# A change to a kernel

A Trainium2 kernel in Tile. Each change is traced through the code before it is run; then its result is given, and at the end why.

## The inputs

From the reference program:

~~~python
kernel_name = 'mk_conv_preact_d4_conv_nhwc256_4b056c'
~~~

The reference program's inputs, by name, type and shape:

~~~text
x: float32 [16, 64, 64, 256]
L0_conv_embeddings: float32 [256, 1024]
L1_conv_Wf: float32 [256, 32]
L1_conv_bf: float32 [32]
L1_conv_Wg: float32 [256, 32]
L1_conv_bg: float32 [32]
L1_conv_Wh: float32 [256, 256]
L1_conv_bh: float32 [256]
L2_conv_w1: float32 [256]
L2_conv_b1: float32 [1]
L2_conv_w2: float32 [256]
L2_conv_b2: float32 [1]
L2_conv_w3: float32 [256]
L2_conv_b3: float32 [1]
L3_conv_w_qkv: float32 [256, 384]
L3_conv_w_out: float32 [128, 256]
L3_conv_b_out: float32 [256]
L3_conv_gamma: float32 [256]
L3_conv_beta: float32 [256]
~~~

## The kernel

This version passes the check below. Parts that the changes do not touch are left out, as marked.

~~~python
import heapq
from contextlib import ExitStack
import concourse.bass as bass
import concourse.tile as tile
from concourse import bass_isa, mybir
from concourse._compat import with_exitstack
from concourse.masks import make_identity
F32 = mybir.dt.float32
BF16 = mybir.dt.bfloat16
U32 = mybir.dt.uint32
AF = mybir.ActivationFunctionType
ALU = mybir.AluOpType
AX = mybir.AxisListType
P = 128
C = 256
NK = C // P
TOK = 4096
NT = TOK // P
CH = 4
NCHUNK = NT // CH
CW = CH * P
G = 32
GC = C // G
ROW = 64
CODES = 1024
CK = 32
HEADS = 4
DH = 32
URGENT = 3000
LAG1, LEN1 = 0.06, 0.7
LAGR = 0.03
# ... lines 32 to 37 stand in the diff
    tc: tile.TileContext,
    x, xT, emb, emb_rows, wf, bf, wg, bg, wh, bh,
    w1, b1, w2, b2, w3, b3,
    w_qkv, w_out, b_out, gamma, beta,
    out,
):
    nc = tc.nc
    nb = x.shape[0]
    ctx.enter_context(nc.allow_non_contiguous_dma(reason="small weight vectors"))
# ... lines 47 to 53 stand in the diff
    wts = ctx.enter_context(tc.tile_pool(name="wts", bufs=1))
    small = ctx.enter_context(tc.tile_pool(name="small", bufs=2))
    dram = ctx.enter_context(tc.tile_pool(name="dram", bufs=2, space=bass.MemoryType.DRAM))
    ps_m = ctx.enter_context(tc.tile_pool(name="ps_m", bufs=4, space=bass.MemoryType.PSUM))
    ps_w = ctx.enter_context(tc.tile_pool(name="ps_w", bufs=2, space=bass.MemoryType.PSUM))
    def bank(name):
        return ps_m.tile([P, 512], F32, tag="pm", name=name)
    def wide(name):
        return ps_w.tile([P, 1024], F32, tag="pw", name=name)
    ident = const.tile([P, P], F32, name="ident")
    make_identity(nc, ident)
    def blocks(name, size, value):
        t = const.tile([P, P], F32, name=name)
# ... lines 67 to 70 left out
            out=v, in_=v, compare_op=ALU.is_ge, fill=0.0, base=0,
            pattern=[[-size, n], [0, size]], channel_multiplier=1,
        )
        nc.gpsimd.affine_select(
            out=v, in_=v, compare_op=ALU.is_ge, fill=0.0, base=size - 1,
            pattern=[[size, n], [0, size]], channel_multiplier=-1,
# ... lines 77 to 84 stand in the diff
    neg_mat = s1p.tile([P, P], F32, tag="t4", name="neg_mat", bufs=5)
    nc.vector.memset(neg_mat, -1.0)
    neg32 = const.tile([P, 32], F32, name="neg32")
    nc.vector.memset(neg32, -1.0)
    half = const.tile([P, 1], F32, name="half")
# ... lines 90 to 95 stand in the diff
    ones3 = const.tile([P, P], BF16, name="ones3")
    nc.gpsimd.memset(ones3, 0.0)
    nc.gpsimd.memset(ones3[0:PARTS, :], 1.0)
    below = const.tile([P, PARTS - 1], F32, name="below")
    nc.gpsimd.memset(below, 1.0)
    nc.gpsimd.affine_select(
# ... lines 102 to 104 left out
    def row_tile(name):
        t = const.tile([P, 2, C], BF16, name=name)
        nc.gpsimd.memset(t, 0.0)
        return t
    h_row, qv_row, x_row = row_tile("h_row"), row_tile("qv_row"), row_tile("x_row")
    def put_row(dst, v, weight, tag, plus=None):
        v3 = small.tile([P, NK, PARTS], F32, tag="v3", name=f"v3_{tag}")
        nc.scalar.copy(v3, v.unsqueeze(2).to_broadcast([P, NK, PARTS]))
        pb = bank(f"prow_{tag}")
        weight(pb[:PARTS, :C], v3, plus)
        row = small.tile([PARTS, C], F32, tag="prow", name=f"row_{tag}", bufs=1)
        nc.scalar.copy(row, pb[:PARTS, :C])
        for n in range(PARTS - 1):
            top = small.tile([PARTS, C], BF16, tag="ptop", name=f"top_{tag}_{n}", bufs=1)
            nc.gpsimd.tensor_copy(top, row)
            off = small.tile([PARTS, C], F32, tag="poff", name=f"off_{tag}_{n}", bufs=1)
            nc.gpsimd.tensor_tensor(off, top, below[0:PARTS, n : n + 1].to_broadcast([PARTS, C]), ALU.mult)
            nc.gpsimd.tensor_tensor(row, row, off, ALU.subtract)
        nc.gpsimd.tensor_copy(dst[0:PARTS, :, :], row.unsqueeze(1).to_broadcast([PARTS, 2, C]))
    def by_weight(w):
        def make(out, v3, plus):
            for k in range(NK):
                nc.tensor.matmul(
                    out, lhsT=v3[:, k, :], rhs=w[:, k, :], start=(k == 0), stop=(plus is None and k == NK - 1),
                    skip_group_check=True,
                )
            for k in range(NK if plus is not None else 0):
                nc.tensor.matmul(
                    out[:, k * P : (k + 1) * P], lhsT=plus[:, k, :], rhs=ident, start=False, stop=(k == NK - 1),
# ... lines 134 to 136 left out
    def by_identity(out, v3, plus):
        for k in range(NK):
            nc.tensor.matmul(out[:, k * P : (k + 1) * P], lhsT=v3[:, k, :], rhs=ident, start=True, stop=True)
    e_raw = s2p.tile([P, NK, CODES], F32, tag="x0b", name="e_raw", bufs=2)
    nc.sync.dma_start(out=e_raw, in_=emb.rearrange("(k p) n -> p k n", p=P))
    e2 = const.tile([P, NK, CODES], F32, name="e2")
    nc.scalar.mul(e2, e_raw, 2.0)
    e_sq = s2p.tile([P, NK, CODES], F32, tag="x2b", name="e_sq", bufs=2)
    nc.vector.tensor_tensor(e_sq, e_raw, e_raw, ALU.mult)
    ne2 = const.tile([P, CODES], F32, name="ne2")
    for hf in range(2):
        pe = bank(f"pe_{hf}")
# ... lines 149 to 158 left out
    gam = s3p.tile([P, C], F32, tag="v2", name="gam", bufs=4)
    nc.scalar.dma_start(out=gam, in_=gamma.rearrange("(o n) -> o n", o=1).to_broadcast([P, C]))
    def centred(src, name):
        t = const.tile([P, 2, C], F32, name=name)
        nc.scalar.dma_start(out=t[:, 0, :], in_=src)
        m = small.tile([P, 1], F32, tag="cen", name=f"cen_{name}")
        nc.vector.tensor_reduce(m, t[:, 0, :], AX.X, ALU.add)
        nc.vector.tensor_scalar(m, m, -1.0 / C, None, ALU.mult)
        nc.vector.tensor_scalar(t[:, 0, :], t[:, 0, :], m, None, ALU.add)
        nc.vector.tensor_tensor(t[:, 1, :], t[:, 0, :], gam, ALU.mult)
        return t
    wo2 = centred(w_out, "wo2")
    bo2 = centred(b_out.rearrange("(o n) -> o n", o=1).to_broadcast([P, C]), "bo2")
    nc.vector.tensor_scalar(bo2, bo2, float(DH ** 0.5 / HEADS), None, ALU.mult)
    bfg = const.tile([P, 1], F32, name="bfg")
    for n, v in enumerate((bf, bf, bg, bg)):
        nc.scalar.dma_start(out=bfg[n * CK : (n + 1) * CK, :], in_=v.rearrange("(n o) -> n o", o=1))
    bh3 = const.tile([P, NK, PARTS], F32, name="bh3")
    for n in range(PARTS):
        nc.scalar.dma_start(out=bh3[:, :, n], in_=bh.rearrange("(k p) -> p k", p=P))
    one = const.tile([P, 1], F32, name="one")
    nc.vector.memset(one, 1.0)
    bet = const.tile([P, NK], F32, name="bet")
    nc.scalar.dma_start(out=bet, in_=beta.rearrange("(k p) -> p k", p=P))
    wrow_raw = const.tile([P, NK, 4], F32, name="wrow_raw")
    for n, w in enumerate((w1, w2, w3)):
        nc.scalar.dma_start(out=wrow_raw[:, :, n : n + 1], in_=w.rearrange("(k p o) -> p k o", p=P, o=1))
    wrow_n = const.tile([P, NK, P], F32, name="wrow_n")
    nc.vector.memset(wrow_n, 0.0)
    brow = const.tile([P, 1], F32, name="brow")
    nc.vector.memset(brow, 0.0)
    for n, bias in enumerate((b1, b2, b3)):
        for j in range(4):
            col = 32 * j + n
            nc.scalar.dma_start(out=brow[col : col + 1, :], in_=bias.rearrange("(n o) -> n o", o=1))
    attn = []
    for n in range(2):
        t = const.tile([P, CH, P], F32, name=f"attn_{n}")
        nc.vector.memset(t, 0.0)
        attn.append(t)
    m8s = []
    for n in range(4):
        t = const.tile([P, 8], F32, name=f"m8_{n}")
        nc.vector.memset(t, 3.0e38)
        m8s.append(t)
    def stats_tile(kind, name):
        return small.tile([P, NK, NCHUNK, 6], F32, tag=f"gn_st{kind}", name=name, bufs=1)
    def chunk_stats(st, xt, ch):
        for k in range(NK):
            nc.vector.bn_stats(st[:, k, ch, :], xt[:, k, :])
    def gn_finish(st, kind, b):
        tag = f"{kind}_{b}"
        mv = small.tile([P, NK, 2], F32, tag="gn_mv", name=f"mv_{tag}")
        for k in range(NK):
            nc.vector.bn_aggr(mv[:, k, :], st[:, k, :, :].rearrange("p c s -> p (c s)"))
# ... lines 214 to 220 stand in the diff
        nc.tensor.matmul(pv[:, 0:NK], lhsT=gmat, rhs=mv[:, :, 1], start=True, stop=False)
        nc.tensor.matmul(pv[:, 0:NK], lhsT=gmat, rhs=d2, start=False, stop=True)
# ... lines 223 to 229 stand in the diff
        return scale, nmean, nbias
    def scaled(t, scale, engine):
        for k in range(NK):
            v = t[:, k]
            if engine is nc.scalar:
                nc.scalar.activation(v, v, AF.Copy, scale=scale[:, k : k + 1])
            else:
                engine.tensor_scalar(v, v, scale[:, k : k + 1], None, ALU.mult)
    norm0 = {}
    def stats0(b):
# ... lines 240 to 242 left out
        for ch in range(NCHUNK):
            xt = xb.tile([P, NK, CW], F32, tag="xb", name=f"xs_{tag}_{ch}")
            nc.sync.dma_start(out=xt, in_=src[:, :, ch * CW : (ch + 1) * CW])
            chunk_stats(st, xt, ch)
            yield 1.5
        with tc.high_priority(offset=URGENT):
            norm0[b] = gn_finish(st, "n0", b)
        yield 2
    x1_d, norm1 = {}, {}
    def stage1(b):
        tag = f"s1_{b}"
        scale, _, nbias = norm0.pop(b)
        src = xT[b].rearrange("(k p) n -> p k n", p=P)
        tok = x[b].rearrange("(t p) c -> p t c", p=P)
        xt, xc, xn, nx2, pxt = {}, {}, {}, {}, {}
        def load(ch):
            xt[ch] = xa.tile([P, NK, CW], F32, tag="xa", name=f"xt_{tag}_{ch}")
            nc.sync.dma_start(out=xt[ch], in_=src[:, :, ch * CW : (ch + 1) * CW])
        def tokens(ch):
            xc[ch] = s1p.tile([P, CH, C], F32, tag="xc", name=f"xc_{tag}_{ch}")
            nc.sync.dma_start(out=xc[ch], in_=tok[:, ch * CH : (ch + 1) * CH, :])
        def norm(ch):
            xn[ch] = s1p.tile([P, NK, CW], F32, tag="xn", name=f"xn_{tag}_{ch}")
            sq = s1p.tile([P, NK, CW], F32, tag="t4", name=f"sq_{tag}_{ch}", bufs=5)
            for k in range(NK):
                nc.scalar.activation(
                    xn[ch][:, k, :], xt[ch][:, k, :], AF.Identity, bias=nbias[:, k : k + 1], scale=scale[:, k : k + 1]
                )
                nc.scalar.activation(
                    sq[:, k, :], xt[ch][:, k, :], AF.Square, bias=nbias[:, k : k + 1], scale=scale[:, k : k + 1]
                )
            px = bank(f"px_{tag}_{ch}")
            for t in range(CH):
                for k in range(NK):
                    nc.tensor.matmul(
                        px[32 * t : 32 * t + 32, :P], lhsT=neg32, rhs=sq[:, k, t * P : (t + 1) * P],
                        start=(k == 0), stop=(k == NK - 1),
                    )
            xrow = small.tile([P, P], F32, tag="xrow", name=f"xrow_{tag}_{ch}", bufs=1)
            nc.scalar.copy(xrow, px[:, :P])
            pxt[ch] = bank(f"pxt_{tag}_{ch}")
            nc.tensor.transpose(pxt[ch][:, :P], xrow, ident)
        def norm_rows(ch):
            px = pxt.pop(ch)
            nx2[ch] = small.tile([P, CH], F32, tag="x2", name=f"nx2_{tag}_{ch}")
            nc.vector.tensor_copy(nx2[ch], px[:, :P].rearrange("p (t n) -> p t n", n=32)[:, :, 0])
        st1 = stats_tile(1, f"st1_{tag}")
        x1_d[b] = []
        def back(ch):
            for k in range(NK):
                pt = bank(f"pt_{tag}_{ch}_{k}")
                for t in range(CH):
                    nc.tensor.transpose(
                        pt[:, t * P : (t + 1) * P], xc[ch][:, t, k * P : (k + 1) * P], ident
                    )
# ... lines 298 to 304 stand in the diff
        norm(0)
        norm_rows(0)
        tokens(0)
        yield 4
        for ch in range(NCHUNK):
            for t in range(CH):
                T = ch * CH + t
                nn = s1p.tile([P, CODES], F32, tag="t4", name=f"nn_{tag}_{T}", bufs=5)
                nc.scalar.activation(nn, ne2, AF.Identity, bias=nx2[ch][:, t : t + 1])
                pd = wide(f"pd_{tag}_{T}")
                for hf in range(2):
                    cols = slice(hf * 512, (hf + 1) * 512)
                    for k in range(NK):
                        nc.tensor.matmul(
                            pd[:, cols], lhsT=xn[ch][:, k, t * P : (t + 1) * P], rhs=e2[:, k, cols],
                            start=(k == 0), stop=(k == NK - 1),
                        )
                nd = s1p.tile([P, CODES], F32, tag="t4", name=f"nd_{tag}_{T}", bufs=5)
                m8 = m8s[T % 4]
                nc.vector.tensor_tensor_reduce(
                    out=nd, in0=pd, in1=nn, scale=1.0, scalar=-3.0e38, op0=ALU.add, op1=ALU.max,
                    accum_out=m8[:, 0:1],
                )
                i8 = small.tile([P, 8], U32, tag="i8", name=f"i8_{tag}_{T}", bufs=4)
                nc.vector.max_index(i8, m8, nd)
                nc.gpsimd.indirect_dma_start(
                    out=xc[ch][:, t, :], out_offset=None,
                    in_=emb_rows, in_offset=bass.IndirectOffsetOnAxis(ap=i8[:, 0:1], axis=0),
                    compute_op=ALU.add,
                )
                yield 4
                if t == 1:
                    if ch + 1 < NCHUNK:
                        norm(ch + 1)
                        yield 2
                if t == 2:
                    if ch + 1 < NCHUNK:
                        norm_rows(ch + 1)
# ... lines 343 to 348 stand in the diff
                        load(ch + 2)
        back(NCHUNK - 1)
        with tc.high_priority(offset=URGENT):
            norm1[b] = gn_finish(st1, "n1", b)
        yield 3
    x2_d, norm2 = {}, {}
    def layer1(b):
        tag = f"l1_{b}"
        scale, nmean, _ = norm1.pop(b)
        x1 = x1_d.pop(b)
        wfg_n = wts.tile([P, NK, 2 * CK], F32, tag="wfg_n", name=f"wfg_{tag}")
        load_wfg(wfg_n)
        wh_n = wts.tile([P, NK, C], F32, tag="wh_n", name=f"wh_{tag}")
        nc.sync.dma_start(out=wh_n, in_=wh.rearrange("(k p) n -> p k n", p=P))
        xt = {}
        def load(ch):
            xt[ch] = xm.tile([P, NK, CW], F32, tag="xm", name=f"xt_{tag}_{ch}")
            nc.sync.dma_start(out=xt[ch], in_=x1[ch])
        load(0)
        load(1)
        with tc.high_priority(offset=URGENT):
            scaled(wfg_n, scale, nc.scalar)
            scaled(wh_n, scale, nc.vector)
            pb = bank(f"pb_{tag}")
            for n in range(4):
                for k in range(NK):
                    nc.tensor.matmul(
                        pb[n * CK : (n + 1) * CK, 0:1], lhsT=wfg_n[:, k, (n // 2) * CK : (n // 2 + 1) * CK],
                        rhs=nmean[:, k : k + 1], start=(k == 0), stop=(k == NK - 1),
                    )
            bfg_n = small.tile([P, 1], F32, tag="bfg_n", name=f"bfg_{tag}")
            nc.scalar.activation(bfg_n, pb[:, 0:1], AF.Identity, bias=bfg)
            put_row(h_row, nmean, by_weight(wh_n), f"h_{tag}", plus=bh3)
        yield 5
        hs = {}
        st2 = stats_tile(2, f"st2_{tag}")
        def attend(ch):
            X = xt[ch]
            pfg = bank(f"pfg_{tag}_{ch}")
            HW = CW // 2
            for k in range(NK):
                for n in range(4):
                    nc.tensor.matmul(
                        pfg[n * CK : (n + 1) * CK, :HW], lhsT=wfg_n[:, k, (n // 2) * CK : (n // 2 + 1) * CK],
                        rhs=X[:, k, (n % 2) * HW : (n % 2 + 1) * HW], start=(k == 0), stop=(k == NK - 1),
                    )
            fg = s1p.tile([2 * CK, 2, HW], F32, tag="t4", name=f"fg_{tag}_{ch}", bufs=5)
            for n in range(2):
                part = slice(2 * n * CK, 2 * (n + 1) * CK)
                nc.scalar.activation(fg[:, n, :], pfg[part, :HW], AF.Identity, bias=bfg_n[part, :])
            ph = wide(f"ph_{tag}_{ch}").rearrange("p (t c) -> p t c", c=C)
            for t in range(CH):
                for k in range(NK):
                    nc.tensor.matmul(
                        ph[:, t, :], lhsT=X[:, k, t * P : (t + 1) * P], rhs=wh_n[:, k, :],
                        start=(t % 2 == 0 and k == 0), stop=False, skip_group_check=True,
                    )
                if t % 2 == 1:
                    nc.tensor.matmul(
                        ph[:, t - 1 : t + 1, :], lhsT=ones3, rhs=h_row, start=False, stop=True, skip_group_check=True
# ... lines 409 to 414 stand in the diff
                part = slice(n * CK, (n + 1) * CK)
                for t in range(2):
                    cols = slice(t * P, (t + 1) * P)
                    nc.tensor.matmul(psc[:, t, :], lhsT=fg[part, 1, cols], rhs=fg[part, 0, cols], start=True, stop=True)
                for r in range(2):
                    rows = slice(r * ROW, (r + 1) * ROW)
                    nc.scalar.activation(at[rows, 2 * n : 2 * n + 2, rows], psc[rows, 0:2, rows], AF.Tanh, scale=0.5)
            for r in range(2):
                rows = slice(r * ROW, (r + 1) * ROW)
                nc.scalar.activation(at[rows, :, rows], at[rows, :, rows], AF.Identity, scale=0.5, bias=half[rows, :])
        x2_d[b] = []
        def mix(ch):
            at = attn[ch % 2]
            po = wide(f"po_{tag}_{ch}").rearrange("p (k n) -> p k n", k=NK)
            for t in range(CH):
                for k in range(NK):
                    nc.tensor.matmul(
                        po[:, k, t * P : (t + 1) * P], lhsT=hs[ch][:, t, k * P : (k + 1) * P], rhs=at[:, t, :],
                        start=True, stop=True,
# ... lines 434 to 452 stand in the diff
    gates_d, rows_d = {}, {}
    def rows2(b):
        tag = f"r2_{b}"
        scale, nmean, _ = norm2[b]
        with tc.high_priority(offset=URGENT):
            pb = bank(f"pbr_{tag}")
            for k in range(NK):
                nc.scalar.activation(
                    wrow_n[:, k, :].rearrange("p (j n) -> p j n", n=32)[:, :, 0:3],
                    wrow_raw[:, k : k + 1, 0:3].to_broadcast([P, 4, 3]), AF.Copy, scale=scale[:, k : k + 1],
                )
            for k in range(NK):
                nc.tensor.matmul(
                    pb[:, 0:1], lhsT=wrow_n[:, k, :], rhs=nmean[:, k : k + 1], start=(k == 0), stop=(k == NK - 1)
# ... lines 467 to 473 stand in the diff
            for j in range(4):
                xt = xb.tile([P, NK, CW], F32, tag="xb", name=f"xr_{tag}_{h}_{j}")
                nc.sync.dma_start(out=xt, in_=x2_d[b][4 * h + j])
                part = slice(32 * j, 32 * j + 32)
                for k in range(NK):
                    nc.tensor.matmul(
                        pr[part, :], lhsT=wrow_n[:, k, part], rhs=xt[:, k, :], start=(k == 0), stop=(k == NK - 1)
                    )
# ... lines 482 to 489 stand in the diff
            nc.vector.tensor_copy(
                x01[:, 16 * h : 16 * h + 16, :].rearrange("p (j t) n -> p j t n", t=CH),
# ... lines 492 to 502 stand in the diff
        ab = small.tile([P, 2], F32, tag="ab", name=f"ab_{tag}", bufs=1)
        nc.gpsimd.partition_all_reduce(ab, ext, P, bass_isa.ReduceOp.max)
        nmax = small.tile([P, NT], F32, tag="nmax", name=f"nmax_{tag}", bufs=1)
        nc.vector.tensor_scalar(nmax, x01[:, :, 1], ab[:, 0:1], -1.0, ALU.mult, ALU.mult)
# ... lines 507 to 550 stand in the diff
        scale, nmean, _ = norm2.pop(b)
        gd, x2 = gates_d.pop(b), x2_d.pop(b)
        st3 = stats_tile(3, f"st3_{tag}")
        xm_ = small.tile([P, NK], F32, tag="xm", name=f"xm_{tag}")
# ... lines 555 to 561 stand in the diff
                out=gb,
                in_=gd[ch * CH : (ch + 1) * CH, :].rearrange("t p -> (t p)").rearrange("(o n) -> o n", o=1)
                .to_broadcast([P, CW]),
            )
            for k in range(NK):
                u = s3p.tile([P, CW], F32, tag="u2", name=f"u_{tag}_{ch}_{k}")
                nc.scalar.activation(u, gb, AF.Identity, bias=one, scale=scale[:, k : k + 1])
                nc.vector.scalar_tensor_tensor(
# ... lines 570 to 579 stand in the diff
        yield 2
    def stage3(b):
        tag = f"s3_{b}"
        dst = out[b].rearrange("(t p) c -> p t c", p=P)
        x3 = x3_d.pop(b)
        scale, nmean, xm_ = norm3.pop(b)
        wk_n = wts.tile([P, NK, P], F32, tag="wk_n", name=f"wk_{tag}")
        nc.sync.dma_start(out=wk_n, in_=w_src[:, :, 1, :])
# ... lines 588 to 594 stand in the diff
            put_row(qv_row, nmean, by_weight(wqv_n), f"qv_{tag}")
        yield 4
        nkm = small.tile([P, NCHUNK], F32, tag="nkm", name=f"nkm_{tag}")
        ks = small.tile([P, NCHUNK], F32, tag="ks", name=f"ks_{tag}")
        al = small.tile([P, NCHUNK], F32, tag="al", name=f"al_{tag}")
        ksum = small.tile([P, 1], F32, tag="ksum", name=f"ksum_{tag}")
        ctxa = wts.tile([P, P], F32, tag="ctxa", name=f"ctx_{tag}")
        qvs, qTs = {}, []
        def queries(ch):
            qv = qvs.pop(ch)
            pq = bank(f"pq_{tag}_{ch}")
            for t in range(CH):
                nc.tensor.transpose(pq[:, t * P : (t + 1) * P], qv[:, t, 0, :], ident)
# ... lines 608 to 614 stand in the diff
            nc.sync.dma_start(out=xt, in_=x3[ch])
            pk = bank(f"pk_{tag}_{ch}")
            for k in range(NK):
                nc.tensor.matmul(pk, lhsT=wk_n[:, k, :], rhs=xt[:, k, :], start=(k == 0), stop=(k == NK - 1))
            now = nkm[:, ch : ch + 1]
# ... lines 620 to 626 stand in the diff
            if ch > 0:
                nc.gpsimd.tensor_tensor(ksum, ksum, al[:, ch : ch + 1], ALU.mult)
                nc.gpsimd.tensor_tensor(ksum, ksum, ks[:, ch : ch + 1], ALU.add)
            else:
                nc.gpsimd.tensor_copy(ksum, ks[:, 0:1])
            qv = s3p.tile([P, CH, 2, P], F32, tag="u4", name=f"qv_{tag}_{ch}")
            qvs[ch] = qv
            for pr in range(CH // 2):
                pqv = bank(f"pqv_{tag}_{ch}_{pr}").rearrange("p (j n) -> p j n", j=2)
                for j in range(2):
                    t = 2 * pr + j
                    for k in range(NK):
                        nc.tensor.matmul(
                            pqv[:, j, :], lhsT=xt[:, k, t * P : (t + 1) * P], rhs=wqv_n[:, k, :],
                            start=(j == 0 and k == 0), stop=False, skip_group_check=True,
# ... lines 642 to 653 stand in the diff
            qm = small.tile([P, CH, HEADS], F32, tag="qm", name=f"qm_{tag}_{ch}")
            nc.vector.tensor_reduce(qm, q4, AX.X, ALU.max)
            nc.gpsimd.tensor_tensor(q4, q4, qm.unsqueeze(3).to_broadcast([P, CH, HEADS, DH]), ALU.subtract)
            nc.scalar.activation(qv[:, :, 0, :], qv[:, :, 0, :], AF.Exp)
            qd = small.tile([P, CH, HEADS], F32, tag="qd", name=f"qd_{tag}_{ch}")
            nc.vector.tensor_reduce(qd, q4, AX.X, ALU.add)
            nc.vector.reciprocal(qd, qd)
            nc.gpsimd.tensor_tensor(q4, q4, qd.unsqueeze(3).to_broadcast([P, CH, HEADS, DH]), ALU.mult)
            pc = bank(f"pc_{tag}_{ch}")
            for t in range(CH):
                nc.tensor.matmul(pc[:, :P], lhsT=ek[:, t, :], rhs=qv[:, t, 1, :], start=(t == 0), stop=(t == CH - 1))
            if ch > 0:
                nc.vector.scalar_tensor_tensor(
                    ctxa, ctxa, al[:, ch : ch + 1], pc[:, :P], op0=ALU.mult, op1=ALU.add
# ... lines 668 to 670 left out
            yield 5
        queries(NCHUNK - 1)
        rk = small.tile([P, 1], F32, tag="rk", name=f"rk_{tag}")
        nc.vector.reciprocal(rk, ksum)
        with tc.high_priority(offset=URGENT):
            pt = bank(f"pct_{tag}")
            nc.tensor.transpose(pt[:, :P], ctxa, ident)
            ctx_bd = wts.tile([P, P], F32, tag="ctx_bd", name=f"ctxbd_{tag}")
            nc.vector.tensor_tensor(ctx_bd, pt[:, :P], hmask, ALU.mult)
            pw = bank(f"pw_{tag}")
            nc.tensor.matmul(pw, lhsT=ctx_bd, rhs=wo2, start=True, stop=True)
            wctx = wts.tile([P, 2, C], F32, tag="wctx", name=f"wctx_{tag}")
# ... lines 683 to 725 stand in the diff
        free[stage] = start + length
        tasks.append((start, length, gen, total))
        return start + length
    for b in range(nb):
        left = nb - 1 - b
# ... lines 731 to 741 stand in the diff
    heapq.heapify(queue)
    while queue:
        now, n = heapq.heappop(queue)
        _, length, gen, total = tasks[n]
        step = next(gen, None)
        if step is not None:
            heapq.heappush(queue, (now + length * step / total, n))
# ... lines 749 to 752 left out
):
    import numpy as np
    import concourse.bacc as bacc
    from concourse.bass_utils import run_bass_kernel_spmd
    x = np.asarray(x)
    emb = np.asarray(L0_conv_embeddings)
    given = [
        ("x", x.reshape(x.shape[0], TOK, C)),
        ("xT", x.reshape(x.shape[0], TOK, C).transpose(0, 2, 1)),
        ("emb", emb),
        ("emb_rows", emb.T),
# ... lines 764 to 772 left out
    for name, a in given:
        a = np.ascontiguousarray(a)
        arrays[f"in_{name}"] = a
        args.append(nc.dram_tensor(f"in_{name}", a.shape, mybir.dt.from_np(a.dtype), kind="ExternalInput").ap())
    o = nc.dram_tensor("out_0", (x.shape[0], TOK, C), F32, kind="ExternalOutput").ap()
# ... lines 778 to 781 left out
~~~

## The check

Each version is built for the chip and then run in the instruction-level simulator with its race detector on. The run must end, and the outputs must be finite and agree with the reference within bounds. A version can fail by a data race, a semaphore race, a deadlock, NaN or inf, wrong values, a read of memory that it has not written, or a refusal by the build. The simulator fills memory that was never written with NaN and refuses most reads of bytes that still belong to an earlier tile. Tile gives a tile its slot at its first write; tiles of one tag take their slots in the order in which the code first writes them, while other ready work may be reordered; a deadlock over slots is found when the kernel is built.

## Change 1, to the kernel above

~~~diff
--- before.py
+++ after.py
@@ -32,6 +32,7 @@
 LAG2 = 0.17
 LAG3, LENG = 0.06, 0.8
 LAG4 = 0.04
+LEN3 = {0: 0.4, 1: 0.33, 2: 0.37}
 @with_exitstack
 def kernel_body(
     ctx: ExitStack,
@@ -47,7 +48,8 @@
     const = ctx.enter_context(tc.tile_pool(name="const", bufs=1))
     xa = ctx.enter_context(tc.tile_pool(name="xa", bufs=3))
     xm = ctx.enter_context(tc.tile_pool(name="xm", bufs=3))
-    xb = ctx.enter_context(tc.tile_pool(name="xb", bufs=5))
+    xb = ctx.enter_context(tc.tile_pool(name="xb", bufs=3))
+    xg = ctx.enter_context(tc.tile_pool(name="xg", bufs=2))
     s1p = ctx.enter_context(tc.tile_pool(name="s1p", bufs=2))
     s2p = ctx.enter_context(tc.tile_pool(name="s2p", bufs=1))
     s3p = ctx.enter_context(tc.tile_pool(name="s3p", bufs=2))
@@ -77,8 +79,6 @@
         )
         return t
     gmat = blocks("gmat", GC, 1.0 / GC)
-    ngmat = const.tile([P, P], F32, name="ngmat")
-    nc.vector.tensor_scalar(ngmat, gmat, -1.0, None, ALU.mult)
     dmat = const.tile([P, P], F32, name="dmat")
     nc.vector.tensor_tensor(dmat, ident, gmat, ALU.subtract)
     hmask = blocks("hmask", DH, 1.0)
@@ -90,6 +90,8 @@
     nc.vector.memset(half, 0.5)
     mhalf = const.tile([P, 4], F32, name="mhalf")
     nc.vector.memset(mhalf, -0.5)
+    eps3 = const.tile([P, 1], F32, name="eps3")
+    nc.vector.memset(eps3, 1e-3)
     eps5 = const.tile([P, 1], F32, name="eps5")
     nc.vector.memset(eps5, 1e-5)
     PARTS = 3
@@ -214,7 +216,7 @@
         mean = mv[:, :, 0]
         pg = bank(f"pg_{tag}")
         nc.tensor.matmul(pg[:, 0:NK], lhsT=dmat, rhs=mean, start=True, stop=True)
-        nc.tensor.matmul(pg[:, NK : 2 * NK], lhsT=ngmat, rhs=mean, start=True, stop=True)
+        nc.tensor.matmul(pg[:, NK : 2 * NK], lhsT=gmat, rhs=mean, start=True, stop=True)
         d2 = small.tile([P, NK], F32, tag="gn_d", name=f"d_{tag}")
         nc.scalar.activation(d2, pg[:, 0:NK], AF.Square)
         pv = bank(f"pv_{tag}")
@@ -223,7 +225,7 @@
         scale = small.tile([P, NK], F32, tag=f"gn_s{kind}", name=f"s_{tag}", bufs=3)
         nc.scalar.activation(scale, pv[:, 0:NK], AF.Identity, bias=eps5)
         nmean = small.tile([P, NK], F32, tag=f"gn_nm{kind}", name=f"nm_{tag}", bufs=3)
-        nc.scalar.copy(nmean, pg[:, NK : 2 * NK])
+        nc.scalar.activation(nmean, pg[:, NK : 2 * NK], AF.Copy, scale=-1.0)
         nc.gpsimd.tensor_tensor(scale, scale, mhalf[:, 0:NK], ALU.pow)
         nbias = small.tile([P, NK], F32, tag=f"gn_nb{kind}", name=f"nb_{tag}", bufs=3)
         nc.gpsimd.tensor_tensor(nbias, nmean, scale, ALU.mult)
@@ -298,7 +300,7 @@
                 nc.scalar.copy(xt[ch][:, k, :], pt)
             chunk_stats(st1, xt[ch], ch)
             d = dram.tile([P, NK, CW], F32, tag=f"x1_{ch}", name=f"x1_{tag}_{ch}")
-            nc.sync.dma_start(out=d, in_=xt.pop(ch))
+            nc.scalar.dma_start(out=d, in_=xt.pop(ch))
             x1_d[b].append(d)
         load(0)
         load(1)
@@ -343,6 +345,7 @@
                     if ch > 0:
                         back(ch - 1)
                         yield 2
+                if t == 3:
                     if ch + 1 < NCHUNK:
                         tokens(ch + 1)
                     if ch + 2 < NCHUNK:
@@ -409,6 +412,7 @@
                     )
             hs[ch] = s1p.tile([P, CH, C], F32, tag="h", name=f"h_{tag}_{ch}")
             nc.scalar.copy(hs[ch], ph)
+            yield 5
             at = attn[ch % 2]
             for n in range(2):
                 psc = bank(f"psc_{tag}_{ch}_{n}").rearrange("p (t i) -> p t i", i=P)
@@ -434,19 +438,23 @@
                     )
             nc.vector.tensor_tensor(xt[ch], po, xt[ch], ALU.add)
             chunk_stats(st2, xt[ch], ch)
-            d = dram.tile([P, NK, CW], F32, tag=f"x2_{ch}", name=f"x2_{tag}_{ch}", bufs=4)
-            nc.sync.dma_start(out=d, in_=xt[ch])
-            x2_d[b].append(d)
             if ch + 2 < NCHUNK:
                 load(ch + 2)
-        attend(0)
-        yield 6
+        def store(ch):
+            d = dram.tile([P, NK, CW], F32, tag=f"x2_{ch}", name=f"x2_{tag}_{ch}", bufs=4)
+            nc.sync.dma_start(out=d, in_=xt.pop(ch))
+            x2_d[b].append(d)
+        yield from attend(0)
+        yield 2
         for ch in range(NCHUNK):
+            if ch > 0:
+                store(ch - 1)
             if ch + 1 < NCHUNK:
-                attend(ch + 1)
-                yield 6
+                yield from attend(ch + 1)
+                yield 2
             mix(ch)
-            yield 4
+            yield 3
+        store(NCHUNK - 1)
         with tc.high_priority(offset=URGENT):
             norm2[b] = gn_finish(st2, "n2", b)
         yield 2
@@ -467,7 +475,7 @@
                 )
             brow_n = small.tile([P, 1], F32, tag="brow_n", name=f"brow_{tag}")
             nc.scalar.activation(brow_n, pb[:, 0:1], AF.Identity, bias=brow)
-        x01 = small.tile([P, NT, 2], F32, tag="x01", name=f"x01_{tag}", bufs=3)
+        x01 = small.tile([P, NT, 2], F32, tag="x01", name=f"x01_{tag}", bufs=2)
         rd = dram.tile([3, 2, 4, CW], F32, tag="rows", name=f"rows_{tag}", bufs=3)
         for h in range(2):
             pr = bank(f"pr_{tag}_{h}")
@@ -482,8 +490,7 @@
             rows = s1p.tile([P, CW], F32, tag="t4", name=f"rows_{tag}_{h}", bufs=5)
             nc.scalar.activation(rows, pr, AF.Identity, bias=brow_n)
             for n in range(3):
-                for j in range(4):
-                    nc.sync.dma_start(out=rd[n : n + 1, h, j, :], in_=rows[32 * j + n : 32 * j + n + 1, :])
+                nc.scalar.dma_start(out=rd[n, h], in_=rows[n : n + 97 : 32, :])
             pt = bank(f"prt_{tag}_{h}")
             for t in range(CH):
                 nc.tensor.transpose(pt[:, t * P : (t + 1) * P], rows[:, t * P : (t + 1) * P], ident)
@@ -492,11 +499,18 @@
                 pt.rearrange("p (t j n) -> p j t n", j=4, n=32)[:, :, :, 0:2],
             )
             yield 4
-        rows_d[b] = x01, rd
-    def stage2(b):
+        rows_d[b] = x01, rd, [spread_rows(rd, b, 0)]
+    def spread_rows(rd, b, h):
+        x0b = s2p.tile([P, TOK // 2], F32, tag="x0b", name=f"x0b_{b}_{h}", bufs=2)
+        x2b = s2p.tile([P, TOK // 2], F32, tag="x2b", name=f"x2b_{b}_{h}", bufs=2)
+        for dst, n in ((x0b, 0), (x2b, 2)):
+            nc.sync.dma_start(
+                out=dst, in_=rd[n : n + 1, h, :, :].rearrange("o j n -> o (j n)").to_broadcast([P, TOK // 2])
+            )
+        return x0b, x2b
+    def stage2(b, parts=1):
         tag = f"s2_{b}"
-        HT = TOK // 2
-        x01, rd = rows_d.pop(b)
+        x01, rd, halves = rows_d.pop(b)
         ext = small.tile([P, 2], F32, tag="ext", name=f"ext_{tag}", bufs=1)
         nc.vector.tensor_reduce(ext[:, 0:1], x01[:, :, 0], AX.X, ALU.max)
         nc.vector.tensor_reduce(ext[:, 1:2], x01[:, :, 0], AX.X, ALU.min, negate=True)
@@ -507,44 +521,47 @@
         nc.vector.scalar_tensor_tensor(nmax, x01[:, :, 1], ab[:, 1:2], nmax, op0=ALU.mult, op1=ALU.min)
         den = small.tile([P, 2, NT], F32, tag="den", name=f"den_{tag}", bufs=1)
         num = small.tile([P, 2, NT], F32, tag="num", name=f"num_{tag}", bufs=1)
-        halves = []
-        for h in range(2):
-            x0b = s2p.tile([P, HT], F32, tag="x0b", name=f"x0b_{tag}_{h}", bufs=2)
-            x2b = s2p.tile([P, HT], F32, tag="x2b", name=f"x2b_{tag}_{h}", bufs=2)
-            for dst, n in ((x0b, 0), (x2b, 2)):
-                nc.sync.dma_start(
-                    out=dst, in_=rd[n : n + 1, h, :, :].rearrange("o j n -> o (j n)").to_broadcast([P, HT])
-                )
-            halves.append((x0b, x2b))
+        halves.append(spread_rows(rd, b, 1))
+        gd = dram.tile([NT, P], F32, tag="gate", name=f"gd_{tag}")
+        gates_d[b] = gd
         yield 2
-        for h, (x0b, x2b) in enumerate(halves):
-            for T in range(NT):
-                ex = s2p.tile([P, HT], F32, tag="ex", name=f"ex_{tag}_{h}_{T}", bufs=2)
-                nc.scalar.activation(
-                    ex, x0b, AF.Exp, bias=nmax[:, T : T + 1], scale=x01[:, T, 1:2], accum_out=den[:, h, T : T + 1]
-                )
-                nc.vector.tensor_tensor_reduce(
-                    out=ex, in0=ex, in1=x2b, scale=1.0, scalar=0.0, op0=ALU.mult, op1=ALU.add,
-                    accum_out=num[:, h, T : T + 1],
-                )
-                yield 2.4
-        gate = small.tile([P, NT], F32, tag="gate", name=f"gate_{tag}", bufs=1)
-        nc.vector.tensor_tensor(gate, den[:, 0, :], den[:, 1, :], ALU.add)
-        nc.vector.reciprocal(gate, gate)
-        nsum = small.tile([P, NT], F32, tag="nsum", name=f"nsum_{tag}", bufs=1)
-        nc.vector.tensor_tensor(nsum, num[:, 0, :], num[:, 1, :], ALU.add)
-        nc.vector.tensor_tensor(gate, gate, nsum, ALU.mult)
-        nc.scalar.activation(gate, gate, AF.Exp, scale=-1.0)
-        nc.vector.tensor_scalar(gate, gate, 1.0, None, ALU.add)
-        nc.vector.reciprocal(gate, gate)
-        pg = bank(f"pgt_{tag}")
-        nc.tensor.transpose(pg[:NT, :P], gate, ident)
-        grow = small.tile([NT, P], F32, tag="grow", name=f"grow_{tag}")
-        nc.vector.tensor_copy(grow, pg[:NT, :P])
-        gd = dram.tile([NT, P], F32, tag="gate", name=f"gd_{tag}")
-        nc.sync.dma_start(out=gd, in_=grow)
-        gates_d[b] = gd
-        yield 4
+        rest = gate2(b) if parts > 1 else None
+        for part in range(parts):
+            those = range(part * NT // parts, (part + 1) * NT // parts)
+            for h, (x0b, x2b) in enumerate(halves):
+                for T in those:
+                    ex = s2p.tile([P, TOK // 2], F32, tag="ex", name=f"ex_{tag}_{h}_{T}", bufs=2)
+                    nc.scalar.activation(
+                        ex, x0b, AF.Exp, bias=nmax[:, T : T + 1], scale=x01[:, T, 1:2], accum_out=den[:, h, T : T + 1]
+                    )
+                    nc.vector.tensor_tensor_reduce(
+                        out=ex, in0=ex, in1=x2b, scale=1.0, scalar=0.0, op0=ALU.mult, op1=ALU.add,
+                        accum_out=num[:, h, T : T + 1],
+                    )
+                    yield 2.4
+            n = len(those)
+            cols = slice(those[0], those[0] + n)
+            gate = small.tile([P, NT], F32, tag="gate", name=f"gate_{tag}_{part}", bufs=1)[:, 0:n]
+            nc.vector.tensor_tensor(gate, den[:, 0, cols], den[:, 1, cols], ALU.add)
+            nc.vector.reciprocal(gate, gate)
+            nsum = small.tile([P, NT], F32, tag="nsum", name=f"nsum_{tag}_{part}", bufs=1)[:, 0:n]
+            nc.vector.tensor_tensor(nsum, num[:, 0, cols], num[:, 1, cols], ALU.add)
+            nc.vector.tensor_tensor(gate, gate, nsum, ALU.mult)
+            nc.scalar.activation(gate, gate, AF.Exp, scale=-1.0)
+            nc.vector.tensor_scalar(gate, gate, 1.0, None, ALU.add)
+            nc.vector.reciprocal(gate, gate)
+            pg = bank(f"pgt_{tag}_{part}")
+            nc.tensor.transpose(pg[:n, :P], gate, ident)
+            grow = small.tile([NT, P], F32, tag="grow", name=f"grow_{tag}_{part}", bufs=1)
+            nc.scalar.copy(grow[:n, :], pg[:n, :P])
+            nc.scalar.dma_start(out=gd[cols, :], in_=grow[:n, :])
+            yield 2
+            if rest is not None and part >= parts // 2 - 1:
+                yield next(rest)
+                if part > parts // 2:
+                    yield next(rest)
+        if rest is not None:
+            yield from rest
     x3_d, norm3 = {}, {}
     def gate2(b):
         tag = f"g2_{b}"
@@ -555,7 +572,7 @@
         nc.gpsimd.tensor_tensor(xm_, bet, nmean, ALU.subtract)
         x3 = []
         for ch in range(NCHUNK):
-            xt = xb.tile([P, NK, CW], F32, tag="xb", name=f"xg_{tag}_{ch}")
+            xt = xg.tile([P, NK, CW], F32, tag="xg", name=f"xg_{tag}_{ch}")
             nc.sync.dma_start(out=xt, in_=x2[ch])
             gb = s3p.tile([P, CW], F32, tag="gb", name=f"gb_{tag}_{ch}", bufs=1)
             nc.sync.dma_start(
@@ -570,10 +587,10 @@
                     xt[:, k, :], xt[:, k, :], nmean[:, k : k + 1], u, op0=ALU.add, op1=ALU.mult
                 )
             chunk_stats(st3, xt, ch)
+            yield 4
             d = dram.tile([P, NK, CW], F32, tag=f"x3_{ch}", name=f"x3_{tag}_{ch}", bufs=3)
             nc.sync.dma_start(out=d, in_=xt)
             x3.append(d)
-            yield 4
         with tc.high_priority(offset=URGENT):
             scale, nmean, _ = gn_finish(st3, "n3", b)
         x3_d[b], norm3[b] = x3, (scale, nmean, xm_)
@@ -588,7 +605,6 @@
         wqv_n = wts.tile([P, NK, 2 * P], F32, tag="wqv_n", name=f"wqv_{tag}")
         nc.sync.dma_start(out=wqv_n[:, :, 0:P], in_=w_src[:, :, 0, :])
         nc.sync.dma_start(out=wqv_n[:, :, P:], in_=w_src[:, :, 2, :])
-        put_row(x_row, xm_, by_identity, f"x_{tag}")
         with tc.high_priority(offset=URGENT):
             scaled(wk_n, scale, nc.scalar)
             scaled(wqv_n, scale, nc.vector)
@@ -608,7 +624,7 @@
             qT = s3p.tile([P, CW], F32, tag="v2", name=f"qT_{tag}_{ch}", bufs=4)
             nc.scalar.activation(qT, pq, AF.Copy, scale=float(DH ** -0.5))
             qd_ = dram.tile([P, CW], F32, tag=f"qT_{ch}", name=f"qd_{tag}_{ch}")
-            nc.sync.dma_start(out=qd_, in_=qT)
+            nc.scalar.dma_start(out=qd_, in_=qT)
             qTs.append(qd_)
         for ch in range(NCHUNK):
             xt = xb.tile([P, NK, CW], F32, tag="xb", name=f"xk_{tag}_{ch}")
@@ -620,7 +636,7 @@
             nc.vector.tensor_reduce(now, pk, AX.X, ALU.max, negate=True)
             if ch > 0:
                 last = nkm[:, ch - 1 : ch]
-                nc.gpsimd.tensor_scalar(now, now, last, None, ALU.min)
+                nc.vector.tensor_scalar(now, now, last, None, ALU.min)
                 nc.scalar.activation(al[:, ch : ch + 1], last, AF.Exp, scale=-1.0, bias=now)
             kx = s3p.tile([P, CW], F32, tag="v2", name=f"kx_{tag}_{ch}", bufs=4)
             nc.scalar.activation(kx, pk, AF.Exp, bias=now, accum_out=ks[:, ch : ch + 1])
@@ -642,12 +658,14 @@
                         )
                 nc.tensor.matmul(pqv, lhsT=ones3, rhs=qv_row, start=False, stop=True, skip_group_check=True)
                 nc.scalar.copy(qv[:, 2 * pr : 2 * pr + 2, :, :].rearrange("p j s n -> p j (s n)"), pqv)
+            if ch == 0:
+                put_row(x_row, xm_, by_identity, f"x_{tag}")
+            yield 5
             pkt = bank(f"pkt_{tag}_{ch}")
             for t in range(CH):
                 nc.tensor.transpose(pkt[:, t * P : (t + 1) * P], kx[:, t * P : (t + 1) * P], ident)
             ek = s3p.tile([P, CH, P], F32, tag="v2", name=f"ek_{tag}_{ch}", bufs=4)
             nc.scalar.copy(ek.rearrange("p t d -> p (t d)"), pkt)
-            yield 5
             if ch > 0:
                 queries(ch - 1)
             q4 = qv[:, :, 0, :].rearrange("p t (h d) -> p t h d", d=DH)
@@ -683,43 +701,67 @@
             nc.vector.scalar_tensor_tensor(
                 wctx, pw.rearrange("p (s c) -> p s c", s=2), rk, bo2, op0=ALU.mult, op1=ALU.add
             )
+            pw = bank(f"pwt_{tag}")
+            for k in range(NK):
+                nc.tensor.transpose(pw[:, k * P : (k + 1) * P], wctx[:, 0, k * P : (k + 1) * P], ident)
+            wT = wts.tile([P, NK, P], F32, tag="wT", name=f"wT_{tag}")
+            nc.scalar.copy(wT.rearrange("p k d -> p (k d)"), pw[:, : NK * P])
+            pw = bank(f"pgr_{tag}")
+            for k in range(NK):
+                nc.tensor.matmul(pw[:, :P], lhsT=wT[:, k, :], rhs=wT[:, k, :], start=(k == 0), stop=(k == NK - 1))
+            gram = wts.tile([P, P], F32, tag="gram", name=f"gram_{tag}")
+            nc.scalar.activation(gram, pw[:, :P], AF.Copy, scale=1.0 / C)
         yield 4
+        qs, prods, rss = {}, {}, {}
+        def form(ch):
+            qs[ch] = s3p.tile([P, CW], F32, tag="qo", name=f"qo_{tag}_{ch}")
+            nc.sync.dma_start(out=qs[ch], in_=qTs[ch])
+            pz = bank(f"pz_{tag}_{ch}")
+            nc.tensor.matmul(pz, lhsT=gram, rhs=qs[ch], start=True, stop=True)
+            prods[ch] = s3p.tile([P, CW], F32, tag="v2", name=f"qz_{tag}_{ch}", bufs=4)
+            nc.vector.tensor_tensor(prods[ch], pz, qs[ch], ALU.mult)
+        def variance(ch):
+            prod = prods.pop(ch)
+            pv = bank(f"pvr_{tag}_{ch}")
+            for t in range(CH):
+                nc.tensor.matmul(pv[:, t : t + 1], lhsT=prod[:, t * P : (t + 1) * P], rhs=one, start=True, stop=True)
+            rss[ch] = small.tile([P, CH], F32, tag="ln_rs", name=f"lrs_{tag}_{ch}")
+            nc.scalar.activation(rss[ch], pv[:, 0:CH], AF.Identity, bias=eps3)
+            nc.gpsimd.tensor_tensor(rss[ch], rss[ch], mhalf, ALU.pow)
+        form(0)
+        yield 3
+        variance(0)
+        yield 3
+        before = None
         for ch in range(NCHUNK):
             xt = xb.tile([P, NK, CW], F32, tag="xb", name=f"xo_{tag}_{ch}")
             nc.sync.dma_start(out=xt, in_=x3[ch])
-            qT = s3p.tile([P, CW], F32, tag="qo", name=f"qo_{tag}_{ch}")
-            nc.sync.dma_start(out=qT, in_=qTs[ch])
+            qT, rs = qs.pop(ch), rss.pop(ch)
             y = s3p.tile([P, CH, C], F32, tag="u4", name=f"y_{tag}_{ch}")
             for pr in range(2):
-                ss = small.tile([P, 2], F32, tag="ln_ss", name=f"lss_{tag}_{ch}_{pr}")
-                pos = []
-                for j in range(2):
-                    t = 2 * pr + j
-                    po = bank(f"po_{tag}_{ch}_{t}").rearrange("p (s c) -> p s c", s=2)
-                    nc.tensor.matmul(po, lhsT=qT[:, t * P : (t + 1) * P], rhs=wctx, start=True, stop=True)
-                    nc.scalar.activation(po[:, 0, :], po[:, 0, :], AF.Square, accum_out=ss[:, j : j + 1])
-                    pos.append(po)
-                rs = small.tile([P, 2], F32, tag="ln_rs", name=f"lrs_{tag}_{ch}_{pr}")
-                nc.gpsimd.tensor_scalar(rs, ss, 1.0 / C, 1e-3, ALU.mult, ALU.add)
-                nc.gpsimd.tensor_tensor(rs, rs, mhalf[:, 0:2], ALU.pow)
+                po = bank(f"po_{tag}_{ch}_{pr}").rearrange("p (j c) -> p j c", c=C)
                 px = bank(f"pxo_{tag}_{ch}_{pr}").rearrange("p (j c) -> p j c", c=C)
                 for j in range(2):
                     t = 2 * pr + j
+                    nc.tensor.matmul(
+                        po[:, j, :], lhsT=qT[:, t * P : (t + 1) * P], rhs=wctx[:, 1, :], start=True, stop=True
+                    )
+                    nc.scalar.activation(y[:, t, :], po[:, j, :], AF.Copy, scale=rs[:, t : t + 1])
                     for k in range(NK):
                         nc.tensor.matmul(
                             px[:, j, k * P : (k + 1) * P], lhsT=xt[:, k, t * P : (t + 1) * P], rhs=ident,
                             is_transpose=True, start=(j == 0 and k == 0), stop=False, skip_group_check=True,
                         )
                 nc.tensor.matmul(px, lhsT=ones3, rhs=x_row, start=False, stop=True, skip_group_check=True)
-                xs = s3p.tile([P, 2, C], F32, tag="v2", name=f"xs_{tag}_{ch}_{pr}", bufs=4)
-                nc.scalar.copy(xs, px)
-                for j in range(2):
-                    t = 2 * pr + j
-                    nc.vector.scalar_tensor_tensor(
-                        y[:, t, :], pos[j][:, 1, :], rs[:, j : j + 1], xs[:, j, :], op0=ALU.mult, op1=ALU.add
-                    )
+                two = y[:, 2 * pr : 2 * pr + 2, :]
+                nc.vector.tensor_tensor(two, px, two, ALU.add)
+                if pr == 0 and before is not None:
+                    nc.sync.dma_start(out=dst[:, (ch - 1) * CH : ch * CH, :], in_=before)
+                if ch + 1 < NCHUNK:
+                    (form, variance)[pr](ch + 1)
                 yield 3
-            nc.sync.dma_start(out=dst[:, ch * CH : (ch + 1) * CH, :], in_=y)
+            before = y
+        nc.sync.dma_start(out=dst[:, TOK // P - CH :, :], in_=before)
     tasks, free = [], {}
     def task(stage, ready, length, gen, total):
         start = max(ready, free.get(stage, 0.0))
@@ -731,11 +773,14 @@
         if b > 0:
             tasks.append((b - 0.7, 0.5, stats0(b), 14))
         task("search", b, 1.0, stage1(b), 160)
-        end = task("layer1", b + 1 + LAG1, LEN1 if left and b else 0.35, layer1(b), 90)
+        end = task("layer1", b + 1 + LAG1, LEN1 if left and b else 0.35, layer1(b), 88)
         task("rows", end + LAGR, 0.1, rows2(b), 8)
-        end = task("exps", end + LAG2, 1.0 if left else 0.6, stage2(b), 160)
-        end = task("gate", end + LAG3, 0.15 if left < 2 else LENG, gate2(b), 36)
-        task("layer3", end + LAG4, (0.5, 0.7)[left] if left < 2 else 1.0, stage3(b), 140)
+        if left:
+            end = task("exps", end + LAG2, 1.0, stage2(b), 160)
+            end = task("gate", end + LAG3, 0.15 if left == 1 else LENG, gate2(b), 36)
+        else:
+            end = task("exps", end + LAG2, 0.65, stage2(b, NCHUNK), 200)
+        task("layer3", end + LAG4, LEN3.get(left, 1.0), stage3(b), 160)
     for _ in stats0(0):
         pass
     queue = [(start, n) for n, (start, _, _, _) in enumerate(tasks)]
~~~

### Trace

1. Hunks in order.
- `LEN3`: schedule lengths.
- `xb` 5→3 bufs, new pool `xg` with 2.
- `ngmat` removed; `eps3` added.
- `nmean` now from `gmat` and a Copy with `scale=-1.0`.
- `x1` store moves to the scalar queue; `tokens`/`load` move to `t == 3`.
- `attend` yields; `store` is split from `mix` (`xm`, 3 bufs).
- `x01` 3→2 bufs; `rd` written by a partition-stepped DMA.
- `spread_rows` half 0 is issued in `rows2` (tags `x0b`, `x2b`).
- `stage2` in parts, with `gate2` interleaved for the last batch; `grow` bufs=1.
- `gate2` uses `xg` and stores after the yield.
- `put_row(x_row…)` moved; `qd_` store to scalar; `min` to vector; one yield moved.
- New `wT`, `gram`, `form`, `variance`; output loop rewritten.
- Task table.

2. Group norm. `gmat` times mean, scaled by −1, equals the old `ngmat` product. ScalarE reads PSUM and writes SBUF, which is legal.

3. `stage1`. `norm(ch+1)` at t=1 reads `xt[ch+1]`, loaded at t=3 of trip ch−1 (or by `load(1)`). At t=3 of trip ch, `back(ch-1)` has already popped its tile, so `xa` holds ch, ch+1, ch+2: three slots. `tokens(ch+1)` reuses the `xc` slot read by `back(ch-1)` and precedes the first gather of ch+1.

4. `layer1`. Does the later store exhaust `xm`? ch=0: `mix(0)` loads 2, live 0,1,2. ch=1: `store(0)`, `attend(2)`, `mix(1)` loads 3 into the slot of 0. ch=7: `store(6)`, `mix(7)`, `store(7)`. Never above three. Yields sum to 5+8·7+8·3+2 = 87 against 88, so `norm2[b]` exists before `rows2` starts at end+0.03.

5. `rows[n : n + 97 : 32, :]` names partitions n, n+32, n+64, n+96, at most 98; shape [4,512] matches `rd[n, h]`. All 128 partitions of `rows` are written by the activation. The Trainium skill, "DMA: Bandwidth & Descriptors", states that the partition comes from dim 0 only and that partition steps in later dims mis-address; this step is in dim 0. The rule that dim 0 steps exactly one row is given for compute engines, and this is a DMA.

6. Slots `x0b`/`x2b` (2 each). With nb=4 the times are: exps(0) 1.58–2.58, exps(1) 2.93–3.93, exps(2) 3.93–4.93, exps(3) from 4.93. `spread_rows(rd,2,0)` is emitted at 3.89, and half 0 of batch 1 is finished at 2.93+78.8/160 = 3.42. `spread_rows(rd,3,0)` comes at 4.54, half 0 of batch 2 ends at 4.42. Each wanted slot has its readers emitted earlier. `x01` of batch 3 is written from 4.44, and batch 1's last read is before 3.93, so two bufs suffice.

7. Parts, last batch. `parts`=8, `those` = 4p..4p+3, so part p writes the `gd` rows of chunk p. `next(rest)` runs at part 3 → chunk 0, part 4 → 1, part 5 → 2,3, part 6 → 4,5, part 7 → 6,7. Every chunk is at most the finished part, so no `gb` load reads unwritten rows. `yield from rest` stores chunk 7 and sets `x3_d`. The yields sum to 205.6, above the constant 200: `x3_d` is set at 0.65·203.6/200 = 0.662 after the start, and layer3 begins at 0.69. The pop finds its entry.

8. Overlap of two `gate2`. gate(2) runs 4.99–5.14; `gate2(3)` first runs at 4.93+0.65·86.8/200 = 5.21, so `st3` and `gb` (bufs=1) are free. In `xg` the store of chunk ch precedes the allocation of ch+1.

9. `x_row` is written at ch=0 of the first loop and read only in the output loop. `stage3` yields sum to 4+80+4+6+48 = 142 of 160, so batch b is fully emitted before b+1 overwrites `x_row`. `now`/`last` on VectorE is a read-after-write on `nkm` that Tile tracks and guards.

10. Variance. With W = `wctx[:, 0, :]` [128,256], the old value was Σ_c (qᵀW)²/C. `wT[:, k, :]` is block k of Wᵀ; the two matmuls, `start=(k == 0)`, give WWᵀ, and `gram` = WWᵀ/C. `pz` = gram·q [128,512], one bank; `prods` = pz∘q; the matmul with `one` sums over partitions into `pv[:, t]`. Each column is a lone `start=True` matmul, and the Trainium skill, "PSUM — Partial Sum Buffer", states that this clears bits and not data. `eps3` carries 1e-3 and keeps the base positive; `mhalf` is [P,4], equal to CH. GpSimd touches SBUF only.

11. Output loop. `po[:, j, :]` are disjoint 256-column halves without accumulation; `px` is another bank with its group unchanged. `tensor_tensor(two, px, two)` has one PSUM input. ch=0: pr 0 `form(1)`, pr 1 `variance(1)`. ch=7: neither. `qo` holds ch and ch+1; `ln_rs` likewise; `u4` holds `before` and `y`, and `before` is stored at pr 0, ahead of the next `y`. The last store covers tiles 28–31. Banks `po`, `px` are consumed before `pz`; with `pxt` held across a yield the count stays within 4. `xb` has one tile held across a yield, out of three.

12. SBUF bytes per partition, padded to 32: const 27,488; `xa`+`xm`+`xb`+`xg` 45,056; `s1p` 45,056; `s2p` 49,152; `s3p` 26,624; `wts` 10,240; `small` 8,640. Total 212,256. The Trainium skill, "SBUF — State Buffer", gives about 208 KiB usable, here about 212,800, a margin of about 550. Growth is +1024+512+32−512−512−256−64 = +224 over the passing 212,032. Lines 149–158 are left out and may allocate.

13. Weighing. No fault certain on any schedule was found. The possible ones are build refusals: the thin space margin first, the stepped-partition source second. The riskiest new access is the early read of `gd` by the interleaved `gate2`, closed by `part >= parts // 2 - 1`, which keeps each chunk behind its part. The version is expected to pass.

Verdict before the run: it passes the check (chance of passing: 72 in 100).

### Result

The version passed the check.

## Why change 1 passed

A near version deadlocked:

~~~text
DeadlockException: Deadlock detected!
Tile wk_s3_15_41224 (needed by I-41225, InstDMACopy from kernel.py::602) is waiting for a slot of tag 'wk_n' of pool 'wts' (bufs=1); all of that tag's slots are held by wk_s3_14_40094.
Tile wqv_s3_15_41226 (needed by I-41227, InstDMACopy from kernel.py::604) is waiting for a slot of tag 'wqv_n' of pool 'wts' (bufs=1); all of that tag's slots are held by wqv_s3_14_40096.
Tile st3_g2_15_39453 (needed by I-39466, InstBNStats from kernel.py::210) is waiting for a slot of tag 'gn_st3' of pool 'small' (bufs=1); all of that tag's slots are held by st3_g2_14_39394.
[cut]
~~~

From that version to this one:

~~~diff
--- before.py
+++ after.py
@@ -557,6 +557,8 @@
             nc.scalar.dma_start(out=gd[cols, :], in_=grow[:n, :])
             yield 2
-            if rest is not None:
+            if rest is not None and part >= parts // 2 - 1:
                 yield next(rest)
+                if part > parts // 2:
+                    yield next(rest)
         if rest is not None:
             yield from rest
~~~

The weakest place is the last batch's `gate2`, which `stage2` drives through `next(rest)` while the previous batch's `gate2` task may still be emitting. Both take `st3` from tag `gn_st3` with `bufs=1`. The rule comes from the code and the message: a second `st3` gets its slot only after `gn_finish` has read the first.

The message names batches 14 and 15, so 15 is likely the last. Times below are computed from the task table, not run. `gate2(14)` starts at 16.99 and emits `gn_finish` at 16.99+0.15·32/36 = 17.12. The last `stage2` starts at 16.93.

In the near version `next(rest)` ran after part 0, at 16.93+0.65·23.2/200 = 17.005. `st3_g2_15_39453` therefore waited on `st3_g2_14_39394`, as the message says. The message is cut, but the cycle likely closes through `xg` (2 bufs). Chunks 0 and 1 of batch 15 (17.005, 17.087) hold both slots behind the blocked `bn_stats`, and chunk 6 of batch 14 (17.09) gets none. The `wk_n` and `wqv_n` waits likely follow, since `stage3(14)` needs that `gn_finish`.

`part >= parts // 2 - 1` delays the first chunk to 16.93+0.65·86.8/200 = 17.21, after 17.12. `if part > parts // 2` only brings the remaining chunks inside the part loop. The yields sum to the same with or without it, and `x3_d` is set at 16.93+0.65·203.6/200 = 17.59, before layer3 starts at 17.62.

On a chip. No chip run of this version is shown, and a pass in the simulator leaves that open.

The trace in hindsight. Step 8 decided it: `gate2` of the last batch starts after the previous one has released `st3`.

Step 13 gives only part of the role of `part >= parts // 2 - 1`: "riskiest new access is the early read of `gd`… closed by" it. With neither that condition nor the second `next(rest)`, as in the near version, chunk p still follows part p, so `gd` is safe; the condition also guards the `gn_st3` slot.

Step 6 guessed nb=4. The message indicates 16, which shifts the tail times by 12 and leaves the gaps unchanged. Step 12's `small` total of 8,640 omits the `st` of `stats0`, allocated in left-out lines: 384 bytes more if it has its own tag, margin about 170.

The pass settles the space margin and the stepped-partition DMA for build and simulator only.

To carry over. When a change starts a generator early inside another task, list its `bufs=1` tags and compute from the task table whether the previous batch's last reader of each is emitted before the new first write.
